# A change to a kernel

A Trainium2 kernel in Tile for eight cores. Each change is traced through the code before it is run; then its result is given, and at the end why.

## The inputs

From the reference program:

~~~python
kernel_name = 'mk_cond_resid_d2_seqx_r2_cde14d'
~~~

The reference program's inputs, by name, type and shape, before any split over the cores:

~~~text
x: bfloat16 [8, 1024, 512]
cond_1024: bfloat16 [8, 512]
L0_cond_base_layer: bfloat16 [512, 512]
L0_cond_w1: bfloat16 [512, 512]
L0_cond_b1: bfloat16 [512]
L0_cond_w2: bfloat16 [512, 8192]
L0_cond_b2: bfloat16 [8192]
L0_cond_ln_g: bfloat16 [512]
L0_cond_ln_b: bfloat16 [512]
L1_cond_weight: bfloat16 [512, 512]
~~~

## The kernel

This version passes the check below.

~~~python
import numpy as np
import concourse.bass as bass
from concourse import mybir
from concourse.masks import make_identity
from concourse.libnrt import (
    PhysicalAddress,
    get_dma_mask_from_physical,
    logical_to_physical_core_id,
)
BF = mybir.dt.bfloat16
F32 = mybir.dt.float32
ALU = mybir.AluOpType
ACTF = mybir.ActivationFunctionType
ET = mybir.EngineType
CORES = ("core_a", "core_b", "hbm")
QUADS = ("core_a", "core_b")
def input_shard_spec():
    return {
        "x": (CORES, None, None),
        "L0_cond_w1": (None, QUADS),
        "L0_cond_b1": (QUADS,),
        "L0_cond_w2": (QUADS, "hbm"),
        "L0_cond_b2": ("hbm",),
    }
def _route(src_logical, dst_logical):
    src = logical_to_physical_core_id(src_logical)
    dst = logical_to_physical_core_id(dst_logical)
    pa = PhysicalAddress.from_phys(dst)
    return pa.rid, pa.pnc, get_dma_mask_from_physical(src, dst)
NT = 8
ENGINES = {ET.PE, ET.DVE, ET.Activation, ET.SP, ET.Pool}
RING = 12
LATE = (3, 6, 7)
FIRST = [((1, 2), 0, 256), ((1, 2), 256, 512)] + [(r, 0, 512) for r in ((4, 5), (6, 7), (3,))]
OTHER = [(r, 0, 512) for r in ((1, 2), (4, 5), (3,), (6, 7))]
GROUPS = [FIRST] + [OTHER] * (NT - 1)
def _pieces(rank, mask, c0, c1):
    cols = [(c0, c1)] if rank in LATE else [(c, c + 256) for c in range(c0, c1, 256)]
    parts = max(1, 32 * (c1 - c0) // 512 // (bin(mask).count("1") * len(cols)))
    n = 128 // parts
    return [(slice(p * n, p * n + n), slice(a, b)) for a, b in cols for p in range(parts)]
def kernel(tc, ins, outs):
    nc = tc.nc
    x, cond = ins["x"], ins["cond_1024"]
    base, W = ins["L0_cond_base_layer"], ins["L1_cond_weight"]
    w1, b1, w2, b2 = (ins["L0_cond_" + k] for k in ("w1", "b1", "w2", "b2"))
    ln_g, ln_b = ins["L0_cond_ln_g"], ins["L0_cond_ln_b"]
    out = outs[0]
    with (
        tc.sbuf_pool(name="sb", bufs=1) as sb,
        tc.psum_pool(name="ps", bufs=1) as ps,
    ):
        def psum(tag, shape, dt=F32, bufs=2):
            return ps.tile(shape, dt, name=tag, tag=tag, bufs=bufs)
        def T(name, shape, dt=BF):
            return sb.tile(shape, dt, name=name)
        recv = T("recv", [128, 8, 32])
        got = [T(f"got{g}", [128, 7, 512]) for g in range(NT)]
        osb = [T(f"osb{g}", [128, 512]) for g in range(NT)]
        ident = T("ident", [128, 128])
        c8 = T("c8", [8, 512])
        g4 = T("g4", [128, 4])
        b4 = T("b4", [128, 4])
        w1s = T("w1s", [128, 4, 128])
        b1s = T("b1s", [128, 1])
        b2s = T("b2s", [4, 1024])
        w2s = [T(f"w2s{t}", [128, 1024])[:, :] for t in range(4)]
        ws2 = [T(f"ws{k}", [128, 2, 512]) for k in range(2)]
        ws = [ws2[t // 2][:, t % 2, :] for t in range(4)]
        bs = [T(f"bs{k}", [128, 4, 256]) for k in range(2)]
        xs = [T(f"xs{k}", [128, 512]) for k in range(NT)]
        def xtile(tt):
            return xs[tt][:]
        with tc.collective(
            replica_groups=[list(range(8))], shared_outs=[recv[:], got[0][:], got[1][:]], sems=RING
        ) as cc, tc.manual_schedule(engines=ENGINES):
            warm = T("warm", [128, 512])
            nc.vector.memset(warm[:], 0.0)
            pid = nc.vector.partition_id()
            xv = x[0, :, :].rearrange("(p t) d -> p t d", t=8)
            bv = base[:, :].rearrange("(t p) o -> p t o", t=4)
            Wv = W[:, :].rearrange("(t p) o -> p t o", t=4)
            nc.scalar.preload_act_table(ACTF.Sqrt)
            nc.sync.dma_start(out=ws2[0][:], in_=Wv[:, 0:2, :])
            nc.sync.dma_start(out=c8[:], in_=cond[:, :])
            nc.sync.dma_start(out=w1s[:], in_=w1[:, :].rearrange("(p c) n -> p c n", c=4))
            nc.gpsimd.dma_start(out=b2s[:], in_=b2[:].rearrange("(t f) -> t f", t=4))
            for t in range(4):
                nc.sync.dma_start(out=w2s[t], in_=w2[:, 1024 * t : 1024 * t + 1024])
                if t == 0:
                    nc.sync.dma_start(out=g4[:], in_=ln_g[:].rearrange("(p c) -> p c", c=4))
                if t == 1:
                    nc.sync.dma_start(out=b4[:], in_=ln_b[:].rearrange("(p c) -> p c", c=4))
            for t in (2, 3):
                nc.sync.dma_start(out=ws2[1][:, t - 2 : t - 1, :], in_=Wv[:, t : t + 1, :])
            nc.sync.dma_start(out=xs[0][:], in_=xv[:, 0, :])
            for k in range(2):
                for i in range(0, 4, 2):
                    j = i + 2
                    nc.sync.dma_start(out=bs[k][:, i:j, :], in_=bv[:, i:j, 256 * k : 256 * k + 256])
            mean1 = T("mean1", [128, 128])
            nc.vector.memset(mean1[:], 1.0 / 512)
            eps5 = T("eps5", [128, 1], F32)
            nc.vector.memset(eps5[:], 1e-5)
            one8 = T("one8", [8, 128])
            nc.vector.memset(one8[:], 1.0)
            eps8 = T("eps8", [128, 1], F32)
            nc.vector.memset(eps8[:], 1e-8)
            make_identity(nc, ident[:])
            nc.gpsimd.dma_start(out=b1s[:], in_=b1[:].unsqueeze(1))
            pwm = psum("out", [128, 512])
            def keep_warm(n, cols=512):
                for _ in range(n):
                    nc.tensor.matmul(pwm[:, 0:cols], warm[:, 0:128], warm[:, 0:cols], start=True, stop=True)
            pct = psum("tr", [128, 4, 8], BF)
            for c in range(4):
                nc.tensor.transpose(pct[:, c, :], c8[:, c::4], ident[0:8, 0:8])
            cT = T("cT", [128, 4, 8])
            nc.scalar.copy(cT[:], pct[:])
            wsq = T("wsq", [128, 4, 512])
            nc.scalar.activation(wsq[:, 0, :], ws[0], ACTF.Square)
            zr = T("zr", [128, NT, 128])
            uT = T("uT", [128, 4, 128])
            nc.gpsimd.tensor_tensor(wsq[:, 1, :], ws[1], ws[1], ALU.mult)
            nc.gpsimd.memset(uT[:], 0.0)
            nc.gpsimd.memset(zr[:], 0.0)
            st = T("st", [8, 6], F32)
            nc.vector.bn_stats(st[:], c8[:])
            mv = T("mv", [8, 2], F32)
            nc.vector.bn_aggr(mv[:], st[:])
            std = T("std", [8, 1], F32)
            nc.scalar.activation(std[:], mv[:, 1:2], ACTF.Sqrt, bias=eps5[0:8, :], scale=1.0)
            nc.scalar.preload_act_table(ACTF.Gelu)
            pm = psum("ms", [128, 8])
            for c in range(4):
                nc.tensor.matmul(pm[:], mean1[:], cT[:, c, :], start=c == 0, stop=c == 3)
            pco = psum("tr", [128, 4, 8], BF)
            for t in range(4):
                nc.tensor.transpose(pco[:, t, :], c8[:, t * 128 : t * 128 + 128], ident[0:8, 0:8])
            ysc = T("ysc", [128, 4], F32)
            nc.vector.tensor_scalar(
                ysc[:], pco[:, :, bass.ds(pid, 1)].rearrange("p t o -> p (t o)"),
                float(1.0 / np.sqrt(np.float32(512))), None, ALU.mult,
            )
            rstd = T("rstd", [8, 1], F32)
            nc.vector.reciprocal(rstd[:], std[:])
            ctr = T("ctr", [128, 4, 8])
            nc.vector.tensor_tensor(
                ctr[:], cT[:], pm[:].unsqueeze(1).to_broadcast([128, 4, 8]), ALU.subtract
            )
            rdiag = T("rdiag", [8, 8])
            nc.vector.tensor_scalar(rdiag[:], ident[0:8, 0:8], rstd[:], None, ALU.mult)
            aeT = T("aeT", [128, 4, 8])
            nc.vector.tensor_tensor(aeT[:], ctr[:], g4[:].unsqueeze(2).to_broadcast([128, 4, 8]), ALU.mult)
            ys2 = T("ys2", [128, 4])
            nc.vector.tensor_tensor(ys2[:], ysc[:], ysc[:], ALU.mult)
            pb2 = psum("ms", [128, 8, 4], BF)
            for r in range(8):
                nc.tensor.transpose(pb2[:, r, :], b2s[:, r::8], ident[0:4, 0:4])
            pr = psum("ms", [128, 8])
            nc.tensor.matmul(pr[:], one8[:], rdiag[:], start=True, stop=True)
            rbc = T("rbc", [128, 8], F32)
            nc.vector.tensor_copy(rbc[:], pr[:])
            ph = psum("y0", [128, 8], bufs=1)
            for c in range(4):
                nc.tensor.matmul(ph[:], w1s[:, c, :], aeT[:, c, :], start=c == 0, stop=c == 3)
            pq = psum("y1", [128, 1], bufs=1)
            for c in range(4):
                nc.tensor.matmul(pq[:], w1s[:, c, :], b4[:, c : c + 1], start=c == 0, stop=c == 3)
            hp = T("hp", [128, 8], F32)
            nc.vector.tensor_tensor(hp[:], ph[:], rbc[:], ALU.mult)
            b1f = T("b1f", [128, 1], F32)
            nc.vector.tensor_tensor(b1f[:], pq[:], b1s[:], ALU.add)
            b2q = T("b2q", [128, 4, 8], F32)
            nc.vector.tensor_scalar(b2q[:].rearrange("p t r -> p r t"), pb2[:], 0.25, None, ALU.mult)
            pd = psum("out", [128, 4])
            def norms(t):
                for ob in range(4):
                    nc.tensor.matmul(
                        pd[:, ob : ob + 1], wsq[:, t, ob * 128 : ob * 128 + 128], ys2[:, t : t + 1],
                        start=t == 0 and ob == 0, stop=t == 3 and ob == 3,
                    )
            norms(0)
            norms(1)
            keep_warm(1, 512)
            hT = T("hT", [128, 8])
            nc.scalar.activation(hT[:], hp[:], ACTF.Gelu, bias=b1f[:], scale=1.0)
            nc.scalar.preload_act_table(ACTF.Sqrt)
            N = [T(f"N{t}", [128, 512]) for t in range(4)]
            def scale(t):
                nc.vector.tensor_scalar(N[t][:], ws[t], ysc[:, t : t + 1], None, ALU.mult)
            scale(0)
            send = T("send", [128, 8, 4, 8])
            dbc = T("dbc", [128, 512])
            def factors(t):
                pw = psum(*(("ms", [128, 8, 8, 8]), ("y0", [128, 8, 8, 8], F32, 1), ("y1", [128, 8, 8, 8], F32, 1))[t % 3])
                for r in range(8):
                    nc.tensor.matmul(
                        pw[:, r, :, :], w2s[t][:, r::8],
                        hT[:].unsqueeze(1).to_broadcast([128, 8, 8]), start=True, stop=True,
                    )
                return pw
            def pack(pw, t):
                nc.vector.tensor_tensor(
                    send[:, :, t, :],
                    pw[:, :, 0, :].rearrange("p r b -> p b r"),
                    b2q[:, t, :].unsqueeze(1).to_broadcast([128, 8, 8]),
                    ALU.add,
                )
            pw = factors(0)
            pack(pw, 0)
            pw = factors(1)
            pack(pw, 1)
            scale(1)
            pw = factors(2)
            nc.scalar.activation(wsq[:, 2, :], ws[2], ACTF.Square)
            nc.vector.tensor_tensor(wsq[:, 3, :], ws[3], ws[3], ALU.mult)
            pack(pw, 2)
            pw = factors(3)
            pack(pw, 3)
            scale(2)
            nc.gpsimd.tensor_copy(xs[1][0:1, 0:1], send[0:1, 0, 2, 7:8])
            inc = cc.remote_dma_broadcast_einops(
                recv[:], send[:].rearrange("p b t r -> p b (t r)"),
                remote_sem=cc.sems[0], rearrange="R P S F -> S P R F",
            )
            cc.wait_inc(cc.sems[0], inc, acquire=[recv[:]])
            for k in range(1, NT):
                nc.sync.dma_start(out=xs[k][:], in_=xv[:, k, :])
            xT = [T(f"xT{tt}", [128, 4, 128]) for tt in range(NT)]
            yT = [[T(f"yT{tt}_{k}", [128, 2, 128]) for k in range(2)] for tt in range(NT)]
            zT = [T(f"zT{tt}", [128, 128]) for tt in range(NT)]
            U = T("U", [128, 512])
            rv = recv[:].rearrange("p (q h) (t r) -> p h t q r", h=2, r=8)
            def transpose_x(tt, evacuate=True):
                pt = psum("tr", [128, 4, 128], BF)
                for it in range(4):
                    nc.tensor.transpose(pt[:, it, :], xtile(tt)[:, it * 128 : it * 128 + 128], ident[:])
                if evacuate:
                    nc.scalar.copy(xT[tt][:], pt[:])
                return pt
            def base0(tt, k, ts=range(2), py=None, its=range(4)):
                py = py or psum(f"y{k}", [128, 2, 128], bufs=1)
                for t in ts:
                    for it in its:
                        nc.tensor.matmul(
                            py[:, t, :], bs[k][:, it, t * 128 : t * 128 + 128], xT[tt][:, it, :],
                            start=it == 0, stop=it == 3,
                        )
                return py
            def evac0(tt, k, py):
                nc.vector.scalar_tensor_tensor(
                    yT[tt][k][:], xT[tt][:, 2 * k : 2 * k + 2, :], 2.0, py[:], ALU.mult, ALU.add
                )
            def z_mm(tt):
                pz = psum("ms", [128, 4, 8])
                for it in range(4):
                    nc.tensor.matmul(pz[:], xT[tt][:, it, :], rv[:, 0, it], start=it == 0, stop=it == 3)
                return pz
            def z_sum(tt, pz):
                with nc.allow_low_precision("z is a bf16 matmul operand"):
                    nc.vector.tensor_reduce(
                        zr[:, tt, 0:8], pz[:].rearrange("p q r -> p r q"), mybir.AxisListType.X, ALU.add
                    )
            def z_t(tt, copy=nc.scalar.copy):
                pt = psum("ms", [128, 128], BF)
                nc.tensor.transpose(pt[:], zr[:, tt, :], ident[:])
                copy(zT[tt][:], pt[:])
            PARTS = [(0, 256), (256, 384), (384, 512)]
            def out_banks():
                pa, pb = (psum("out", [128, 256]) for _ in range(2))
                return pa[:], pb[:, 0:128], psum("y1", [128, 128], bufs=1)[:]
            def layer1(tt, k, po, ts):
                for t in ts:
                    nc.tensor.matmul(
                        po[k], yT[tt][t // 2][:, t % 2, :], N[t][:, slice(*PARTS[k])], start=t == 0, stop=False
                    )
            def close1(tt, k, po):
                o = slice(*PARTS[k])
                nc.tensor.matmul(po[k], zT[tt][:], U[:, o], start=False, stop=True)
                nc.vector.tensor_tensor(osb[tt][:, o], po[k], dbc[:, o], ALU.mult)
            pt0 = [psum("tr", [128, 2, 128], BF) for _ in range(2)]
            for it in range(4):
                nc.tensor.transpose(pt0[it // 2][:, it % 2, :], xtile(0)[:, it * 128 : it * 128 + 128], ident[:])
            keep_warm(1, 64)
            nc.scalar.copy(xT[0][:, 0:2, :], pt0[0][:])
            nc.vector.tensor_copy(xT[0][:, 2:4, :], pt0[1][:])
            scale(3)
            norms(2)
            norms(3)
            di = T("di", [128, 4], F32)
            nc.scalar.activation(di[:], pd[:], ACTF.Sqrt, bias=eps8[:], scale=1.0)
            dd = T("dd", [128, 4])
            with nc.allow_low_precision("d is a bf16 matmul operand"):
                nc.vector.reciprocal(dd[:], di[:])
            diag = [T(f"diag{t}", [128, 128]) for t in (1, 2, 3)]
            for t in (1, 2):
                nc.scalar.mul(diag[t - 1][:], ident[:], di[:, t : t + 1])
            nc.gpsimd.tensor_scalar(diag[2][:], ident[:], di[:, 3:4], None, ALU.mult)
            def add_diag(t):
                o = slice(t * 128, t * 128 + 128)
                nc.vector.tensor_tensor(N[t][:, o], N[t][:, o], diag[t - 1][:], ALU.add)
            nc.vector.scalar_tensor_tensor(N[0][:, 0:128], ident[:], di[:, 0:1], N[0][:, 0:128], ALU.mult, ALU.add)
            add_diag(1)
            py = base0(0, 0)
            evac0(0, 0, py)
            py = base0(0, 1, (0,), its=(0, 1))
            pdb = psum("tr", [128, 512])
            for ob in range(4):
                nc.tensor.matmul(
                    pdb[:, ob * 128 : ob * 128 + 128], dd[:, ob : ob + 1].to_broadcast([128, 128]), ident[:],
                    start=True, stop=True,
                )
            nc.scalar.copy(dbc[:], pdb[:])
            for t in (2, 3):
                add_diag(t)
            def u_mm(k, tag):
                pu = psum(tag, [128, 2, 4, 8], bufs=1 if tag == "y0" else 2)
                for t in (2, 3, 0, 1) if k == 0 else range(4):
                    for ob in range(2):
                        c = 256 * k + 128 * ob
                        nc.tensor.matmul(
                            pu[:, ob, :, :], N[t][:, c : c + 128], rv[:, 1, t],
                            start=t == 2 * (1 - k) and ob == 0, stop=t == 3 - 2 * (1 - k) and ob == 1,
                        )
                return pu
            def u_sum(k, pu):
                with nc.allow_low_precision("U is a bf16 matmul operand"):
                    nc.vector.tensor_reduce(
                        uT[:, 2 * k : 2 * k + 2, 0:8], pu[:].rearrange("p b q r -> p b r q"),
                        mybir.AxisListType.X, ALU.add,
                    )
            def u_t(k, tag):
                pt = psum(tag, [128, 2, 128], BF)
                for ob in range(2):
                    nc.tensor.transpose(pt[:, ob, :], uT[:, 2 * k + ob, :], ident[:])
                nc.vector.tensor_copy(U[:, 256 * k : 256 * k + 256], pt[:].rearrange("p a b -> p (a b)"))
            base0(0, 1, (0,), py, its=(2, 3))
            pz = z_mm(0)
            pu0 = u_mm(0, "ms")
            base0(0, 1, (1,), py)
            u_sum(0, pu0)
            z_sum(0, pz)
            evac0(0, 1, py)
            po = out_banks()
            layer1(0, 0, po, (0, 1))
            pu1 = u_mm(1, "y0")
            u_sum(1, pu1)
            u_t(0, "tr")
            z_t(0)
            transpose_x(1)
            u_t(1, "ms")
            layer1(0, 0, po, (2, 3))
            close1(0, 0, po)
            for k in (1, 2):
                layer1(0, k, po, range(4))
                close1(0, k, po)
            for tt in range(NT):
                if tt:
                    po = out_banks()
                    layer1(tt, 0, po, (0, 1))
                    layer1(tt, 1, po, (0, 1))
                    for k in range(3):
                        layer1(tt, k, po, range(4) if k == 2 else (2, 3))
                        close1(tt, k, po)
                    if tt + 1 < NT:
                        z_sum(tt + 1, z_mm(tt + 1))
                if tt + 1 < NT:
                    for k in range(2):
                        evac0(tt + 1, k, base0(tt + 1, k))
                        if k == 0 and tt == 0:
                            z_sum(tt + 1, z_mm(tt + 1))
                    if tt:
                        z_t(tt + 1)
                if tt + 2 < NT:
                    transpose_x(tt + 2)
                if tt == 0:
                    z_t(1, nc.vector.tensor_copy)
            pause = T("pause", [128, 128])
            ov = out[:, :, :].rearrange("b (p t) d -> p b t d", t=8)
            def gather(rows, cc, sems):
                for arm in tc.SwitchCoreId([ET.Pool, ET.SP], n=128):
                    rank = arm.logical % 8
                    root = arm.logical - rank
                    rid, pnc, mask = _route(arm.logical, root)
                    if rank == 0:
                        cc.wait_entry_barrier(synchronizes=[])
                    sent, sources = 0, []
                    groups = [(g, *grp) for g in rows for grp in GROUPS[g]]
                    for sem, (g, ranks, c0, c1) in zip(sems[1:], groups):
                        if rank == 0:
                            if g == 0 and c0 == 0 and ranks[0] == 1:
                                nc.sync.dma_start(out=ov[:, 0, 0, :], in_=osb[0][:])
                            if ranks[-1] == (7 if g else 3) and g + 1 < NT:
                                nc.sync.dma_start(out=ov[:, 0, g + 1, :], in_=osb[g + 1][:])
                            s = got[g][:, ranks[0] - 1 : ranks[-1], c0:c1]
                            masks = {r: _route(root + r, root)[2] for r in ranks}
                            k = sum(bin(m).count("1") * len(_pieces(r, m, c0, c1)) for r, m in masks.items())
                            cc.wait_inc(sem, k, acquire=[s])
                            nc.sync.dma_start(out=ov[:, ranks[0] : ranks[-1] + 1, g, c0:c1], in_=s)
                        elif rank in ranks:
                            if rank in LATE:
                                nc.gpsimd.tensor_copy(pause[:], osb[g][:, 384:512])
                                if g < 2 and (rank == 3) == (g == 0):
                                    nc.gpsimd.tensor_copy(osb[g][0:1, 511:512], pause[0:1, 127:128])
                            for p, o in _pieces(rank, mask, c0, c1):
                                cc.remote_dma(
                                    got[g][p, rank - 1, o], osb[g][p, o], remote_sem=sem, local_sem=sems[0],
                                    pid=pnc, routing_id=rid, dma_engine_mask=mask,
                                )
                                sent += bin(mask).count("1")
                                sources.append(osb[g][p, o])
                    if rank:
                        cc.wait_inc(
                            sems[0], sent, acquire_for_writing=sources, block_collective=rows[-1] == NT - 1
                        )
            gather([0, 1], cc, [cc.sems[n] for n in (11, 1, 2, 3, 4, 5, 6, 7, 8, 9)])
        for n, rows in enumerate([[g] for g in range(2, NT - 2)] + [[NT - 2, NT - 1]]):
            with tc.collective(
                replica_groups=[list(range(8))], shared_outs=[got[g][:] for g in rows],
                sems=1 + sum(len(GROUPS[g]) for g in rows), stream=f"rows{n % 2}", alternate_barrier_sems=True,
            ) as cc, tc.manual_schedule(engines=ENGINES):
                gather(rows, cc, [cc.sems[-1], *cc.sems[:-1]])
~~~

## The check

Each version is built for the chip and then run in the instruction-level simulator with its race detector on. The run must end, and the outputs must be finite and agree with the reference within bounds. A version can fail by a data race, a semaphore race, a deadlock, NaN or inf, wrong values, a read of memory that it has not written, or a refusal by the build. The simulator fills memory that was never written with NaN and refuses most reads of bytes that still belong to an earlier tile. Tile gives a tile its slot at its first write; tiles of one tag take their slots in the order in which the code first writes them, while other ready work may be reordered; a deadlock over slots is found when the kernel is built. The race detector takes semaphore waits and drains, with what follows from them, as order. Queue order serves between TensorE's matmuls and transposes, except in the row-tile case below; on another engine it does not order a compute instruction's write after an earlier compute instruction's read, whatever the distance. It also counts as data races, when nothing orders them, two engines on one PSUM bank and 32-partition quadrant, reads included; two matmuls from different row tiles of one tiling mode into one bank and quadrant; and two Pool instructions in which different Q7 cores both read or both write the same 16 partitions, the cores being counted from each operand's start partition. A wait on an engine's compute instruction covers its earlier compute instructions. Most reads of SBUF or PSUM bytes last written under another tensor's name are refused, padding included.

## Change 1, to the kernel above

~~~diff
--- before.py
+++ after.py
@@ -414,7 +414,7 @@
                         cc.wait_inc(
                             sems[0], sent, acquire_for_writing=sources, block_collective=rows[-1] == NT - 1
                         )
-            gather([0, 1], cc, [cc.sems[n] for n in (11, 1, 2, 3, 4, 5, 6, 7, 8, 9)])
+            gather([0, 1], cc, [cc.sems[n] for n in (7, 10, 11, 1, 2, 8, 3, 4, 5, 6)])
         for n, rows in enumerate([[g] for g in range(2, NT - 2)] + [[NT - 2, NT - 1]]):
             with tc.collective(
                 replica_groups=[list(range(8))], shared_outs=[got[g][:] for g in rows],
~~~

### Trace

1. Inventory of the diff. It has one hunk, the argument list of the first `gather`. The index tuple goes from `(11, 1, 2, 3, 4, 5, 6, 7, 8, 9)` to `(7, 10, 11, 1, 2, 8, 3, 4, 5, 6)`. It touches only which semaphores of the first collective serve as `sems[0]` and `sems[1:]`. No tile, pool tag, PSUM bank, shape, slice or engine instruction changes.

2. Are all indices in range? The collective is opened with `sems=RING` and `RING = 12`, so 0 to 11 are legal. The new largest index is 11 and the smallest is 1.

3. Does the length still match? `groups` for rows `[0, 1]` holds `len(FIRST)` = 2 + 3 = 5 and `len(OTHER)` = 4, so 9 entries. `sems[1:]` has 10 − 1 = 9 entries. `zip` therefore drops no group.

4. Running the zip by hand:
 - Row 0: ranks (1,2) columns 0–256 get 10; (1,2) columns 256–512 get 11; (4,5) get 1; (6,7) get 2; (3,) gets 8.
 - Row 1: (1,2) get 3; (4,5) get 4; (3,) gets 5; (6,7) get 6.
 - The local semaphore is 7.

5. Do two waits share a semaphore? The set {7, 10, 11, 1, 2, 8, 3, 4, 5, 6} has ten distinct members; 9 goes unused where 10 was unused before. Each group's `cc.wait_inc(sem, k, acquire=[s])` on rank 0 therefore has its own counter, and the `zip` distinctness closes the question.

6. Could the factor broadcast collide? It uses `remote_sem=cc.sems[0]` and its wait is `cc.wait_inc(cc.sems[0], inc, acquire=[recv[:]])`. Index 0 is in neither tuple, so no increment from a row piece can satisfy that wait.

7. Do sender and receiver agree on the index? Both arms are emitted from the same `for sem, (g, ranks, c0, c1) in zip(sems[1:], groups)`. For rank 1 in the first trip, `remote_sem=sem` is index 10, and rank 0 waits on index 10. For the middle trip with rank 3, both sides use 8. For the last trip with ranks 6 and 7, both use 6.

8. Do the counts still match? Rank 0 sums mask bits times `len(_pieces(r, m, c0, c1))` over the group's ranks; a sender issues one `remote_dma` per piece with that same mask. Neither expression contains the semaphore number. The counts are unchanged.

9. Does the local semaphore 7 meet anything else? On ranks 1 to 7 it is raised through `local_sem=sems[0]` and awaited once by `cc.wait_inc(sems[0], sent, ...)`. No `remote_sem` of this collective is 7 any more, because row 1's (1,2), (4,5), (3,), (6,7) moved to 3, 4, 5, 6. The broadcast names no local semaphore in the printed call; what its default is cannot be read here.

10. Does a reused number inherit a stale count from a later or earlier collective? The later ones open their own contexts with `stream=f"rows{n % 2}"` and pass `[cc.sems[-1], *cc.sems[:-1]]`; their lines are untouched. The exchange comes first, so all twelve numbers begin it equally. How the builder maps later contexts onto hardware numbers is not printed, and the Trainium skill does not say. The total allocated stays 12 for this context, so no allocation after it can shift.

11. Is the order of data affected? Rank 0's stores from `got[g]` still follow their own `wait_inc` with `acquire=[s]`. Because each in-flight group keeps a counter of its own, the Trainium skill's warning in its DMA page about two transfers sharing one semaphore, where early completions of one fill the count of the other, does not apply between groups. Within one group the wait asks for the full sum, so a partial sum cannot pass.

12. Weighing. The edit is a one-to-one renumbering, with 0 kept apart, 9 left idle and both sides taking the number from one expression. The riskiest new use is index 7 turning from a remote counter into the local one; the line `for sem, ... in zip(sems[1:], groups)` closes it, since 7 is not in `sems[1:]`. The remaining doubt is the unseen mapping of later contexts' semaphores. The forecast is a pass.

Verdict before the run: it passes the check (chance of passing: 75 in 100).

### Result

The version passed the check.

## Why change 1 passed

A near version failed with a semaphore race:

~~~text
concourse.bass_interp.WorkerRaceCondition: Worker process crashed during simulation: 1 (exit code 1)
Worker 1 raised bass_rust.SemaphoreRace: core 5 (I-903) increments semaphore 101:collective_0_88 from 16 to 24 and is ordered neither after PE (I-6397)'s wait for it >= 16 nor after core 6 (I-318) (incremented it to 2), core 4 (I-318) (incremented it to 4), core 7 (I-318) (incremented it to 6), core 2 (I-318) (incremented it to 8), core 5 (I-318) (incremented it to 10), core 1 (I-318) (incremented it to 12), core 0 (I-318) (incremented it to 14), core 3 (I-318) (incremented it to 16), which that wait counted: on hardware it may land first and be what that wait saw instead.
~~~

From that version to this one:

~~~diff
--- before.py
+++ after.py
@@ -415,5 +415,5 @@
                             sems[0], sent, acquire_for_writing=sources, block_collective=rows[-1] == NT - 1
                         )
-            gather([0, 1], cc, [cc.sems[n] for n in (7, 10, 11, 0, 1, 2, 3, 4, 5, 6)])
+            gather([0, 1], cc, [cc.sems[n] for n in (7, 10, 11, 1, 2, 8, 3, 4, 5, 6)])
         for n, rows in enumerate([[g] for g in range(2, NT - 2)] + [[NT - 2, NT - 1]]):
             with tc.collective(
~~~

The place that could break is index 0. `cc.remote_dma_broadcast_einops(recv[:], ..., remote_sem=cc.sems[0], ...)` counts there, and `cc.wait_inc(cc.sems[0], inc, acquire=[recv[:]])` makes the readers of `recv` (the matmuls on `rv`) wait for 16: eight cores adding 2 each. The new tuple `(7, 10, 11, 1, 2, 8, 3, 4, 5, 6)` has no 0, so in this collective only the broadcast raises that slot, and the ten entries differ, so each of its row groups has its own counter.

The near version had 0 in fourth place. By the `zip`, fourth place is the third entry of `sems[1:]`: row 0, ranks (4, 5). Its message names core 5 raising one semaphore from 16 to 24, unordered with a PE wait for >= 16 and with the eight increments of 2 it counted. That slot is evidently `cc.sems[0]`, and the increment is likely rank 5's `cc.remote_dma` of an `osb[0]` piece. Nothing orders rank 5's send after rank 0's PE wait or after the eight increments which that wait counted, so the send could fill the broadcast's count. An increment ordered neither after a wait nor after the increments which that wait counted is the fault, by the message. In the new tuple ranks (4, 5) use 1, which no other line of this collective touches.

On a chip. No chip run of this version is shown, and a pass in the simulator leaves that open.

The trace in hindsight. The forecast was right. Step 6 decided it: index 0 is in neither tuple, so no row piece can meet the broadcast's wait; the near version's message shows exactly that collision. Steps 4, 5 and 7 recount correctly: ten distinct entries, nine groups, both sides on one index.

Step 9 left open the broadcast's default local semaphore and step 10 the mapping of later contexts, both on unprinted lines; the pass shows neither causes a race in the simulator here. Step 11 rests on the code's per-group counters, which is sound; its cited DMA rule about shared semaphores also describes the near version's hazard.

To carry over. When a collective's semaphore indices are renumbered, list every other use of each index in that collective, and check that a slot awaited for a broadcast is not also raised by a peer's later send that nothing orders after that wait or after the increments it counted.
